# A change to a kernel

A Trainium2 kernel in raw Bass. Each change is traced through the code before it is run; then its result is given, and at the end why.

## The inputs

From the reference program:

~~~python
kernel_name = 'mk_recurrent_d2_jaxref_r4_3d0aa8'
~~~

The reference program's inputs, by name, type and shape:

~~~text
L0_attn_x: float32 [4, 2048, 256]
L0_attn_Ws: float32 [16, 256]
L0_attn_bs: float32 [16]
L0_attn_Wi: float32 [16, 256]
L0_attn_bi: float32 [16]
L0_attn_Wo: float32 [256, 16]
L0_attn_bo: float32 [256]
L0_attn_Wg: float32 [256, 256]
L0_attn_bg: float32 [256]
L0_attn_ln_w: float32 [256]
L0_attn_ln_b: float32 [256]
L0_attn_A: float32 [16, 16]
L0_ffn_Win: float32 [256, 64]
L0_ffn_bin_: float32 [64]
L0_ffn_W1: float32 [64, 16]
L0_ffn_b1: float32 [64, 16]
L0_ffn_W2: float32 [64, 16]
L0_ffn_b2: float32 [64]
L0_ffn_Wout: float32 [64, 256]
L0_ffn_bout: float32 [256]
L1_attn_Wq: float32 [256, 256]
L1_attn_bq: float32 [256]
L1_attn_Wk: float32 [256, 256]
L1_attn_bk: float32 [256]
L1_attn_Wv: float32 [256, 256]
L1_attn_bv: float32 [256]
L1_ffn_wg: float32 [256, 8]
L1_ffn_w1: float32 [8, 256, 1024]
L1_ffn_b1: float32 [8, 1024]
L1_ffn_w2: float32 [8, 1024, 256]
L1_ffn_b2: float32 [8, 256]
~~~

## The kernel

This version passes the check below. Parts that the changes do not touch are left out, as marked.

~~~python
from contextlib import ExitStack
import concourse.bass as bass
from concourse import mybir
P = 128
B, S, D = 4, 2048, 256
KD = D // P
N = B * S
NT = S // P
M, INNER = 64, 16
NR = INNER // 2
NS = 16
GRP = 32
L = 32
NCH = S // L
CPT = P // L
BANK = 512
H, DK = 16, 16
E, TOPK = 8, 2
HID = 1024
HT = HID // P
CAP = TOPK * N // E
NG = N // P
BLK = 4
GRPS = CAP // (BLK * P)
EPS = 1e-5
RANGE_LOG2 = 14
RANGE = float(1 << RANGE_LOG2)
X_SCALE = float(1 << 10)
LEAST = 2.0 ** -40
EXPONENT = 0xFF << 23
SAT = 30.0
# ... lines 32 to 35 left out
ALU = mybir.AluOpType
ACT = mybir.ActivationFunctionType
AX = mybir.AxisListType
C_ID, C_UP, C_ONE, C_IOTA, C_P, C_SAT, C_E = 0, P, 2 * P, 3 * P, 4 * P, 4 * P + 1, 4 * P + 2
C_G = C_E + E
C_ALL = C_G + TOPK * NG
# ... lines 42 to 55 left out
def program(nc, args):
# ... lines 57 to 59 left out
    v.xn3_dram = nc.dram_tensor("xn3_rows", [N, D], F32, kind="Internal").ap()
    v.y_dram = nc.dram_tensor("expert_rows", [TOPK * N, D], F32, kind="Internal").ap()
    stack = ExitStack()
    with stack:
        def sb(name, shape, dt=F32, at=stack):
            return at.enter_context(nc.sbuf_tensor(name, shape, dt))
        v.sem = lambda name: stack.enter_context(nc.semaphore(name))
# ... lines 67 to 100 left out
        with ExitStack() as back:
            v.idx = sb("idx", [P, E * CAP // P + 2 * BLK], I32, at=back)
            v.dst = sb("dst", [P, E * CAP // P + 2 * BLK], I32, at=back)
            v.gate = sb("gate", [P, E * CAP // P + 2 * BLK], at=back)
            route(nc, v)
            experts(nc, v)
        combine(nc, v)
def prepare(nc, v):
    ident, cst = v.ident, v.cst
    with ExitStack() as c:
        def sb(name, shape, dt=F32):
            return c.enter_context(nc.sbuf_tensor(name, shape, dt))
        def psum(name, shape):
            return c.enter_context(nc.psum_tensor(name, shape, F32))
# ... lines 115 to 144 left out
        def load(dst, src):
            loads.append((dst, src))
        load(cst[:, :], v.consts)
        for g in range(B):
# ... lines 149 to 151 left out
            load(ra[r, GRP * g:GRP * g + NS], v.A)
            load(bsi[r, 0:1], v.bs.unsqueeze(1))
            load(bsi[r, 1:2], v.bi.unsqueeze(1))
        for k in range(KD):
            load(woc[:, k, 0:NS], v.Wo[k * P:(k + 1) * P, :])
            load(woc[:, k, NS:NS + 1], v.bo[k * P:(k + 1) * P].unsqueeze(1))
            load(lnwb[:, 0, k:k + 1], v.ln_w[k * P:(k + 1) * P].unsqueeze(1))
            load(lnwb[:, 1, k:k + 1], v.ln_b[k * P:(k + 1) * P].unsqueeze(1))
        for n, w in enumerate((v.Wg, v.Wq, v.Wk, v.Wv)):
            load(big[:, n, :, :], w.rearrange("(k p) d -> p k d", p=P))
        load(win[:, :, :], v.Win.rearrange("(k p) m -> p k m", p=P))
        load(v.wgr[:, :, :], v.wg.rearrange("(k p) e -> p k e", p=P))
        for j in range(2):
# ... lines 165 to 167 left out
            load(w2c[r, :], v.W2[:, NR * j:NR * j + NR])
            load(v.bin2[r, :], v.bin_.unsqueeze(1))
        load(b2f[:, :], v.b2.unsqueeze(1))
        load(v.woa[0:M, :], v.Wout)
        load(v.woa[M:M + 1, :], v.bout.unsqueeze(0))
        load(v.bgate[:, :], v.bg.partition_broadcast(P))
        for n, w in enumerate((v.bq, v.bk, v.bv)):
            load(v.bqkv[:, n, :], w.partition_broadcast(P))
        load(b1r[:, :], v.eb1.rearrange("e (t p) -> (e t) p", p=P))
        NCLEAR = 6
        with nc.Block() as block:
            @block.gpsimd
            def _(pool):
                for n, t in enumerate((rs, ri, ra, bsi, v.wo_pad, zero)):
                    pool.memset(t[:], 0.0).then_inc(cleared, 1)
                    pool.wait_ge(cleared, n + 1)
            @block.sync
            def _(sp):
                sp.wait_ge(cleared, NCLEAR)
                for dst, src in loads:
                    sp.dma_start(dst, src).then_inc(loaded, 16)
                sp.wait_ge(loaded, 16 * len(loads))
            @block.scalar
            def _(act):
                act.wait_ge(cleared, NCLEAR)
                for b in range(B):
                    act.dma_start(v.x_st[:, :, b * D:(b + 1) * D],
                                  v.x[b].rearrange("(t p) d -> p t d", p=P)).then_inc(tables, 16)
                rows = TOPK * N // 16
                for n in range(16):
                    act.dma_start(v.y_dram[n * rows:(n + 1) * rows, :].rearrange("(p r) d -> p (r d)", p=P),
                                  zero[:, :]).then_inc(zeroed, 16)
                act.wait_ge(tables, 16 * B)
                act.wait_ge(zeroed, 16 * 16)
            @block.tensor
            def _(pe):
                pe.wait_ge(loaded, 16 * len(loads))
                for n, m in enumerate((1, 2, 3, 0)):
                    for kd in range(KD):
                        if n >= 2:
                            pe.wait_ge(taken, 2 * (n - 2) + kd + 1)
                        for ke in range(KD):
                            last = pe.transpose(ps[2 * (n % 2) + kd][:, ke * P:(ke + 1) * P],
                                                big[:, m, ke, kd * P:(kd + 1) * P], ident)
                        last.then_inc(turned, 1)
                pe.wait_ge(chain, 1)
                for k in range(KD):
                    last = pe.transpose(ps[4][:, k * P:(k + 1) * P], rs[:, k * P:(k + 1) * P], ident)
                last.then_inc(turned, 1)
                pe.transpose(ps[5][:, 0:P], ra[:, :], ident).then_inc(turned, 1)
                pe.wait_ge(chain, 2)
                for k in range(KD):
                    last = pe.transpose(ps[6][:, k * P:(k + 1) * P], wop[:, k, :], ident)
                last.then_inc(turned, 1)
                pe.transpose(ps[7][:, 0:E * HT], b1r[:, :], ident[0:E * HT, 0:E * HT]).then_inc(turned, 1)
                pe.wait_ge(chain, 3)
                pe.wait_ge(taken, 8)
                for k in range(KD):
                    last = pe.matmul(ps[0][:, 0:1], wu_raw[:, k, :], lnwb[:, 1, k:k + 1],
                                     start=(k == 0), stop=(k == KD - 1))
                last.then_inc(turned, 1)
                for k in range(KD):
                    last = pe.matmul(ps[1][:, 0:D], lnb_b[:, k, :], v.wgate[:, k, :],
                                     start=(k == 0), stop=(k == KD - 1))
                last.then_inc(turned, 1)
                pe.matmul(ps[2][0:M, 0:1], sel[:, :], wbs[:, :], start=True, stop=True).then_inc(turned, 1)
# ... lines 234 to 240 left out
                def linked(ins):
                    done[0] += 1
                    ins.then_inc(link, 1)
                    dve.wait_ge(link, done[0])
# ... lines 245 to 295 left out
def pairs(eng, body):
    with eng.Fori(0, NT // 2 - 1) as i:
        for u in range(2):
            body(i, u, True, True)
    for u in range(2):
        body(NT // 2 - 1, u, u == 0, False)
def tiles(eng, body):
    with eng.Fori(0, NT // 2 - 2) as i:
        for u in range(2):
            body(i, u, 4)
    for i in (NT // 2 - 2, NT // 2 - 1):
        for u in range(2):
            body(i, u, NT - 1 - 2 * i - u)
def mix(nc, v):
    ident = v.ident
    with ExitStack() as c:
        def sb(name, shape, dt=F32):
            return c.enter_context(nc.sbuf_tensor(name, shape, dt))
        def psum(name, shape):
            return c.enter_context(nc.psum_tensor(name, shape, F32))
        sem = v.sem
        NHID = 4
# ... lines 318 to 362 left out
        with nc.Block() as block:
            @block.gpsimd
            def _(pool):
                for s in (q_done,):
                    pool.sem_inc(s, 1)
                for n, (t, value) in enumerate(((gT[M:M + 1, :], 1.0), (mhalf[:, :], -0.5), (eps[:, :], EPS))):
                    pool.memset(t, value).then_inc(open_, 1)
                    pool.wait_ge(open_, n + 1)
                def scales(t):
                    pool.wait_ge(stats, t + 1)
                    pool.tensor_tensor(ta[:, :], mv[:, :, 1], eps[:, :], ALU.add).then_inc(rchain, 1)
                    pool.wait_ge(rchain, 6 * t + 1)
                    pool.tensor_tensor(r1[:, :], ta[:, :], mhalf[:, :], ALU.pow).then_inc(rchain, 1)
                    pool.wait_ge(rchain, 6 * t + 2)
                    pool.tensor_tensor(ta[:, :], mv[:, :, 1], r1[:, :], ALU.mult).then_inc(rchain, 1)
                    pool.wait_ge(rchain, 6 * t + 3)
                    pool.tensor_tensor(ta[:, :], ta[:, :], r1[:, :], ALU.mult).then_inc(rchain, 1)
                    pool.wait_ge(rchain, 6 * t + 4)
                    pool.tensor_tensor(ta[:, :], ta[:, :], eps[:, :], ALU.add).then_inc(rchain, 1)
                    pool.wait_ge(rchain, 6 * t + 5)
                    pool.tensor_tensor(ta[:, :], ta[:, :], mhalf[:, :], ALU.pow).then_inc(rchain, 1)
                    pool.wait_ge(rchain, 6 * t + 6)
                    pool.tensor_tensor(r12[:, :], ta[:, :], r1[:, :], ALU.mult).then_inc(r_ready, 1)
                scales(0)
                def body(i, u, more, two_more):
                    t = 2 * i + u
                    if more:
                        scales(t + 1)
                    pool.wait_ge(sf_ready, t + 1 + 1)
                    xf = xn[u][:, :, :].rearrange("p b d -> p (b d)")
                    pool.tensor_tensor(xf, xf, sf[:, :], ALU.mult).then_inc(xs_ready, 1)
                    pool.wait_ge(xs_ready, t + 1)
                    pool.sem_inc(passed, 1)
                    pool.tensor_tensor(v.x_st[:, t, :], v.x_st[:, t, :], xf, ALU.add).then_inc(q_done, 1)
                pairs(pool, body)
            @block.vector
            def _(dve):
# ... lines 400 to 425 left out
                def body(i, u, more, two_more):
# ... lines 427 to 442 left out
                    dve.sem_inc(passed, 1)
                    dve.tensor_tensor(v.prod_st[:, t, :].rearrange("p (b d) -> p b d", b=B), pG[:, :, :], v.bgate[:, :].unsqueeze(1).broadcast_to([P, B, D]),
                                      ALU.add).then_inc(y_ready, 1)
                    dve.wait_ge(thy_ready, t + 1)
# ... lines 447 to 451 left out
            def _(act):
                for s in (s2_ready, gT_ready, sf_ready):
                    act.sem_inc(s, 1)
                def evac(t, part):
                    act.wait_ge(t_done, 2 * t + part + 1)
                    act.activation((xnT, x2T)[part][:, :, :], pT[:, :, :], ACT.Copy).then_inc(t_evac, 1)
                evac(0, 0)
                evac(0, 1)
                def body(i, u, more, two_more):
                    t = 2 * i + u
                    act.wait_ge(s_done, t + 1)
                    act.wait_ge(hid_ready, 8 * t + 1)
                    act.activation(s2[:, :], pS[:, :], ACT.Identity, bias=v.bin2[:, 0:1]).then_inc(s2_ready, 1)
                    act.wait_ge(hid_used, 8 * t + 8 + 1)
                    act.wait_ge(z_done, t + 1)
                    act.activation(gT[0:M, :], pGU[0:M, :], ACT.Identity, bias=v.gconst[:, 0:1]).then_inc(gT_ready, 1)
                    if more:
                        evac(t + 1, 0)
                    act.wait_ge(y_ready, t + 1 + 1)
                    act.sem_inc(passed, 1)
                    act.activation(v.prod_st[:, t, :], v.prod_st[:, t, :], ACT.Tanh, scale=0.5).then_inc(thy_ready, 1)
                    if more:
                        evac(t + 1, 1)
                    act.wait_ge(z_done, t + 1 + 1)
                    act.wait_ge(q_done, t + 1)
                    act.wait_ge(p_done, t + 1)
                    act.activation(sf[:, :], pZ[:, :, :].rearrange("p b d -> p (b d)"), ACT.Silu).then_inc(sf_ready, 1)
                pairs(act, body)
            @block.tensor
            def _(pe):
                for s in (hid_used, z_done):
                    pe.sem_inc(s, 1)
                pe.wait_ge(open_, 3)
                def turn(t, part, src, ready):
                    pe.wait_ge(ready, t + 1)
                    pe.wait_ge(t_evac, 2 * t + part)
                    for k in range(KD):
                        for b in range(B):
                            last = pe.transpose(pT[:, k, b * P:(b + 1) * P], src[:, b, k * P:(k + 1) * P], ident)
                    last.then_inc(t_done, 1)
                turn(0, 0, xn[0], xn_ready)
                turn(0, 1, x2, x2_ready)
                def body(i, u, more, two_more):
                    t = 2 * i + u
                    pe.wait_ge(t_evac, 2 * t + 1)
                    pe.wait_ge(s2_ready, t + 1)
                    for k in range(KD):
                        last = pe.matmul(pS[:, :], v.win2[:, k, :], xnT[:, k, :], start=(k == 0), stop=(k == KD - 1))
                    last.then_inc(s_done, 1)
                    pe.wait_ge(t_evac, 2 * t + 2)
                    pe.wait_ge(gT_ready, t + 1)
                    for b in range(B):
                        for k in range(KD):
                            last = pe.matmul(pGU[GRP * b:GRP * b + GRP, 0:P], v.wu[:, k, GRP * b:GRP * b + GRP],
                                             x2T[:, k, b * P:(b + 1) * P], start=(k == 0), stop=(k == KD - 1))
                    last.then_inc(u_done, 1)
                    pe.wait_ge(y_ready, t + 1)
                    for b in range(B):
                        for k in range(KD):
                            last = pe.matmul(pG[:, b, :], x2T[:, k, b * P:(b + 1) * P], v.wgate[:, k, :],
                                             start=(k == 0), stop=(k == KD - 1))
                    last.then_inc(g_done, 1)
                    pe.wait_ge(u_evac, t + 1)
                    for r in range(NR):
                        pe.wait_ge(hid_ready, 8 * t + r + 1 + 1)
                        pe.matmul(pGU[0:M, :], v.dsum[:, r, :], hid[r % NHID][:, :], start=(r == 0),
                                  stop=(r == NR - 1)).then_inc(hid_used, 1)
                    if more:
                        turn(t + 1, 0, xn[1 - u], xn_ready)
                    pe.wait_ge(gT_ready, t + 1 + 1)
                    pe.wait_ge(sf_ready, t + 1)
                    for b in range(B):
                        last = pe.matmul(pZ[:, b, :], gT[:, b * P:(b + 1) * P], v.woa[:, :], start=True, stop=True)
                    last.then_inc(z_done, 1)
                    if more:
                        turn(t + 1, 1, x2, x2_ready)
                pairs(pe, body)
def recur(nc, v):
    with ExitStack() as c:
        sem = v.sem
        ends = c.enter_context(nc.sbuf_tensor("r_ends", [P, NCH], F32))
        diff = c.enter_context(nc.sbuf_tensor("r_diff", [P, NCH], F32))
        differs = c.enter_context(nc.sbuf_tensor("r_differs", [P, 1], F32))
        flag = c.enter_context(nc.sbuf_tensor("r_flag", [1, 1], I32))
        pr = c.enter_context(nc.psum_tensor("r_p", [P, L, NCH], F32))
        pf = c.enter_context(nc.psum_tensor("r_pf", [P, BANK], F32))
        STEPS = BANK // NCH
# ... lines 539 to 544 left out
        with nc.Block() as block:
            @block.tensor
            def _(pe):
                def sweep(n, first=False):
                    pe.wait_ge(state, L * n)
                    for q in range(L // STEPS):
                        ins = pe.matmul(pr[:, q * STEPS:(q + 1) * STEPS, :].rearrange("p l c -> p (l c)"), v.ident,
                                        v.u_st[:, q * STEPS:(q + 1) * STEPS, :].rearrange("p l c -> p (l c)"),
                                        start=True, stop=False, skip_group_check=True)
                        if q == 0 and first:
                            ins.then_inc(summed, 1)
                        elif q == 0:
                            pe.matmul(pr[:, 0, 1:NCH], v.at_blk[:, :], v.h_st[:, L - 1, 0:NCH - 1],
                                      start=False, stop=True, skip_group_check=True).then_inc(summed, 1)
                    for l in range(1, L):
                        pe.wait_ge(state, L * n + l)
                        pe.matmul(pr[:, l, :], v.at_blk[:, :], v.h_st[:, l - 1, :],
                                  start=False, stop=True, skip_group_check=True).then_inc(summed, 1)
                sweep(0, first=True)
                sweep(1)
                pe.wait_ge(compared, 2)
                pe.matmul(pf[0:1, 0:1], differs[:, :], v.ones[:, 0:1], start=True, stop=True).then_inc(counted, 1)
                pe.wait_ge(flagged, 1)
                again = pe.value_load(flag[0:1, 0:1], min_val=0, max_val=P)
                with pe.If(again > 0):
                    with pe.Fori(2, NCH + 1) as n:
                        sweep(n)
                pe.nop()
            @block.scalar
            def _(act):
                def sweep(n):
                    for l in range(L):
                        act.wait_ge(summed, L * n + l + 1)
                        act.activation(v.h_st[:, l, :], pr[:, l, :], ACT.Tanh,
                                       bias=v.u_bias[:, 0:1]).then_inc(state, 1)
                sweep(0)
                act.wait_ge(saved, 1)
                sweep(1)
                act.wait_ge(flagged, 1)
                again = act.value_load(flag[0:1, 0:1], min_val=0, max_val=P)
                with act.If(again > 0):
                    with act.Fori(2, NCH + 1) as n:
                        sweep(n)
                act.nop()
            @block.vector
            def _(dve):
                dve.wait_ge(state, L)
                dve.tensor_copy(ends[:, :], v.h_st[:, L - 1, :]).then_inc(saved, 1)
                dve.wait_ge(saved, 1)
                dve.wait_ge(state, 2 * L)
                dve.tensor_tensor(diff[:, :], v.h_st[:, L - 1, :], ends[:, :], ALU.not_equal).then_inc(compared, 1)
                dve.wait_ge(compared, 1)
                dve.tensor_reduce(differs[:, :], diff[:, :], AX.X, ALU.max).then_inc(compared, 1)
                dve.wait_ge(counted, 1)
                dve.tensor_copy(flag[0:1, 0:1], pf[0:1, 0:1]).then_inc(flagged, 1)
def attend(nc, v):
    ident = v.ident
    NP = B * (B + 1) // 2
    PAIR0 = [0, 4, 7, 9]
    PV = 2 * B - 1
    with ExitStack() as c:
        def sb(name, shape, dt=F32):
            return c.enter_context(nc.sbuf_tensor(name, shape, dt))
        def psum(name, shape):
            return c.enter_context(nc.psum_tensor(name, shape, F32))
# ... lines 610 to 667 left out
        SM = 6
        def steps_through(t):
            return PV * (t + 1) + PV + 1
        def spread(ap, n):
            return ap.unsqueeze(1).broadcast_to([P, n, ap.shape[1]])
        with nc.Block() as block:
            @block.sync
            def _(sp):
                for s in xn_out:
                    sp.sem_inc(s, 16)
                rows = v.xn3_dram.rearrange("(b t p) d -> t p b d", b=B, p=P)
                with sp.Fori(0, NT // 2) as i:
                    for u in range(2):
                        t = 2 * i + u
                        sp.wait_ge(xn_ready, t + 1)
                        sp.dma_start(rows[t], xn[u][:, :, :]).then_inc(xn_out[u], 16)
                for u in range(2):
                    sp.wait_ge(xn_out[u], 16 * NT // 2 + 16)
            @block.gpsimd
            def _(pool):
                pool.sem_inc(pv_step, PV + 1)
                for n, (t, value) in enumerate(((mhalf[:, :], -0.5), (eps[:, :], EPS))):
                    pool.memset(t, value).then_inc(open_, 1)
                    pool.wait_ge(open_, n + 1)
                def scale(t):
                    pool.wait_ge(stats, t + 1)
                    pool.tensor_tensor(ta[:, :], mv[:, :, 1], eps[:, :], ALU.add).then_inc(rchain, 1)
                    pool.wait_ge(rchain, t + 1)
                    pool.tensor_tensor(r1[:, :], ta[:, :], mhalf[:, :], ALU.pow).then_inc(r_ready, 1)
                for t in range(3):
                    scale(t)
                def body(i, u, left):
                    t = 2 * i + u
                    n = 0
                    pool.wait_ge(att_ready, t + 1)
                    for j in range(B):
                        w = B - j
                        a = att[u][:, j, j:B, :].unsqueeze(3).broadcast_to([P, w, H, DK])
                        row = vv[u][:, j, :].rearrange("p (h d) -> p h d", d=DK).unsqueeze(1).broadcast_to([P, w, H, DK])
                        o = v.prod_st[:, t, j * D:B * D]
                        part = o if j == 0 else pv[:, 0:w, :].rearrange("p i d -> p (i d)")
                        if n:
                            pool.wait_ge(pv_step, steps_through(t - 1) + n)
                            pool.sem_inc(passed, 1)
                        pool.tensor_tensor(part.rearrange("p (i h d) -> p i h d", i=w, h=H), a, row,
                                           ALU.mult).then_inc(pv_step, 1)
                        n += 1
                        if j:
                            pool.wait_ge(pv_step, steps_through(t - 1) + n)
                            pool.sem_inc(passed, 1)
                            pool.tensor_tensor(o, o, part, ALU.add).then_inc(pv_step, 1)
                            n += 1
                        if j == 1 and left >= 3:
                            scale(t + 3)
                tiles(pool, body)
            @block.vector
# ... lines 724 to 758 left out
                def normalise(t, u, stores):
                    dve.wait_ge(r_ready, t + 1)
                    dve.wait_ge(xn_out[u], 16 * stores + 16)
                    for b in range(B):
                        last = dve.tensor_scalar(xn[u][:, b, :], v.x_st[:, t, b * D:(b + 1) * D],
                                                 mv[:, b, 0:1], r1[:, b:b + 1], ALU.subtract, ALU.mult)
                    last.then_inc(xn_ready, 1)
# ... lines 766 to 809 left out
            def _(act):
                for s in (l_evac, v_evac):
                    act.sem_inc(s, 1)
                def states(t, u, reused=True):
                    if reused:
                        act.wait_ge(o_done, t - 1)
                        act.sem_inc(passed, 1)
                    act.activation(hs[u][:, :, :], v.h_st[:, :, bass.ts(t, CPT)].rearrange("p l c -> p c l"),
                                   ACT.Copy).then_inc(hs_ready, 1)
                def take(dst, src, done, evac, t):
                    act.wait_ge(done, t + 1)
                    act.activation(dst[:, :, :], src[:, :, :], ACT.Copy).then_inc(evac, 1)
                def take_qk(t, u, reused=True):
                    if reused:
                        act.wait_ge(sm, SM * (t - 1) + 1)
                    take(q, pY, q_done, q_evac, t)
                    take(k[u], pX, k_done, k_evac, t)
                def take_v(t, u, reused=True):
                    if reused:
                        act.wait_ge(pv_step, steps_through(t - 2))
                    take(vv[u], pY, v_done, v_evac, t)
                    act.wait_ge(l_done, t + 1)
                    act.sem_inc(passed, 1)
                    act.activation(v.logit_st[:, :, t, :], pL[:, 0:B * E].rearrange("p (b e) -> p b e", e=E),
                                   ACT.Copy).then_inc(l_evac, 1)
                states(0, 0, reused=False)
                states(1, 1, reused=False)
                take(xnT, pT, t_done, t_evac, 0)
                states(2, 0)
                take_qk(0, 0, reused=False)
                take_v(0, 0, reused=False)
                take(xnT, pT, t_done, t_evac, 1)
                take_qk(1, 1)
                def body(i, u, left):
                    t = 2 * i + u
                    act.wait_ge(ex_in, t + 1)
                    act.activation(ex[:, :, :, :], ex[:, :, :, :], ACT.Exp).then_inc(ex_out, 1)
                    if left >= 1:
                        take_v(t + 1, 1 - u)
                    if left >= 3:
                        states(t + 3, 1 - u)
                    if left >= 2:
                        take(xnT, pT, t_done, t_evac, t + 2)
                        take_qk(t + 2, u)
                tiles(act, body)
            @block.tensor
            def _(pe):
                def output(t, u):
                    pe.wait_ge(hs_ready, t + 1)
                    for n in range(2):
                        last = pe.matmul(pX[:, 2 * n:2 * n + 2, :].rearrange("p b d -> p (b d)"),
                                         hs[u][:, :, :].rearrange("p c l -> p (c l)"),
                                         v.wo_pad[:, 2 * n:2 * n + 2, :].rearrange("p b d -> p (b d)"),
                                         start=True, stop=True)
                    last.then_inc(o_done, 1)
                def turn(t, u):
                    pe.wait_ge(xn_ready, t + 1)
                    for kk in range(KD):
                        for b in range(B):
                            last = pe.transpose(pT[:, kk, b * P:(b + 1) * P], xn[u][:, b, kk * P:(kk + 1) * P], ident)
                    last.then_inc(t_done, 1)
# ... lines 871 to 906 left out
def route(nc, v):
    W = NG * E
    K2 = TOPK * NG
    with ExitStack() as c:
        def sb(name, shape, dt=F32):
            return c.enter_context(nc.sbuf_tensor(name, shape, dt))
# ... lines 913 to 919 left out
        before = sb("d_before", [P, E, K2])
# ... lines 921 to 932 left out
        NB = 4
# ... lines 934 to 940 left out
        pin = c.enter_context(nc.psum_tensor("d_pin", [P, TOPK, BANK], F32))
        ptot = c.enter_context(nc.psum_tensor("d_ptot", [P, TOPK, BANK], F32))
        ptab = c.enter_context(nc.psum_tensor("d_ptab", [P, BANK], F32))
# ... lines 944 to 951 left out
        lg = v.logit_st[:, :, :, :].rearrange("p b t e -> p (b t) e")
        expert = v.cst[:, C_E:C_E + E].unsqueeze(1).broadcast_to([P, NG, E])
        def each(ap):
            return ap.unsqueeze(2).broadcast_to([P, NG, E])
        with nc.Block() as block:
            @block.vector
            def _(dve):
                done = [0]
                def linked(ins):
                    done[0] += 1
                    ins.then_inc(link, 1)
                    dve.wait_ge(link, done[0])
# ... lines 964 to 1028 left out
            def _(act):
                act.wait_ge(e_in, 1)
                act.activation(ee[:, :], dl[:, :], ACT.Exp).then_inc(e_out, 1)
            @block.tensor
            def _(pe):
                for s in one_used:
                    pe.sem_inc(s, 1)
                for k in range(TOPK):
                    pe.wait_ge(hot_ready, k + 1)
                    oh = hot[:, k, :, :].rearrange("p g e -> p (g e)")
                    pe.matmul(pin[:, k, :], v.cst[:, C_UP:C_UP + P], oh, start=True, stop=True)
                    pe.matmul(ptot[:, k, :], v.ones, oh, start=True, stop=True).then_inc(counts, 1)
                pe.wait_ge(link, 1)
                pe.matmul(ptab[:, 0:2 * P], v.ident, zero[:, :], start=True, stop=False, skip_group_check=True)
                with pe.Fori(0, K2 // NB) as i:
                    for u in range(NB):
                        pe.wait_ge(one_ready, NB * i + u + 1)
                        pe.matmul(ptab[:, 0:2 * P], ohl[u][:, :], val[u][:, :, :].rearrange("p a b -> p (a b)"),
                                  start=False, stop=False, skip_group_check=True).then_inc(one_used[u], 1)
                pe.matmul(ptab[:, 0:2 * P], v.ident, zero[:, :], start=False, stop=True,
                          skip_group_check=True).then_inc(table, 1)
def experts(nc, v):
    with ExitStack() as c:
        def sb(name, shape, dt=F32):
            return c.enter_context(nc.sbuf_tensor(name, shape, dt))
        def psum(name, shape):
            return c.enter_context(nc.psum_tensor(name, shape, F32))
        sem = v.sem
        W = BLK * P
        HALF = KD * HID
# ... lines 1059 to 1064 left out
        most3 = sb("e_most3", [3, 1])
        diag = sb("e_diag", [3, 3])
        bound = sb("e_bound", [P, 3])
        power = sb("e_power", [P, 3], I32)
        scale = [sb(f"e_scale{n}", [P, 3], I32) for n in range(2)]
        h_scale = [sb(f"e_h_scale{n}", [P, 1]) for n in range(2)]
        y_scale = [sb(f"e_y_scale{n}", [P, 1]) for n in range(2)]
        b1c = [sb(f"e_b1c{n}", [P, HT]) for n in range(2)]
        b2b = [v.logit_st[:, :, :, :].rearrange("p b t e -> p (b t e)")[:, n * D:(n + 1) * D] for n in range(2)]
        icol = [sb(f"e_icol{n}", [P, BLK], I32) for n in range(2)]
        dcol = [sb(f"e_dcol{n}", [P, BLK], I32) for n in range(2)]
        gcol = [sb(f"e_gcol{n}", [P, BLK]) for n in range(2)]
        xg = [sb(f"e_xg{n}", [P, BLK, D]) for n in range(2)]
        x_hi = sb("e_x_hi", [P, KD, W], F16)
        x_lo = sb("e_x_lo", [P, KD, W], F16)
        h_all = [sb(f"e_h_all{n}", [P, W]) for n in range(2)]
        h_hi = sb("e_h_hi", [P, HT, W], F16)
        h_lo = sb("e_h_lo", [P, HT, W], F16)
        yo = [sb(f"e_yo{n}", [P, BLK, D]) for n in range(2)]
        pT = psum("e_pT", [P, KD, BANK])
        NPH = 4
        pH = [psum(f"e_pH{n}", [P, BANK]) for n in range(NPH)]
        pY = psum("e_pY", [P, BLK, D])
        passed = sem("e_passed")
        w1_in = sem("e_w1_in")
        w2_in = sem("e_w2_in")
        w1_hi_ready = sem("e_w1_hi_ready")
        w1_lo_ready = sem("e_w1_lo_ready")
        w2_hi_ready = sem("e_w2_hi_ready")
        w2_lo_ready = sem("e_w2_lo_ready")
        b2_in = [sem(f"e_b2_in{n}") for n in range(2)]
        most_ready = sem("e_most_ready")
        most_turned = sem("e_most_turned")
        diag_ready = sem("e_diag_ready")
        most_spread = sem("e_most_spread")
        step = sem("e_step")
        scales_ready = sem("e_scales_ready")
        icols = sem("e_icols")
        gcols = sem("e_gcols")
        x_in = [sem(f"e_x_in{n}") for n in range(2)]
        t_done = sem("e_t_done")
        x_hi_ready = sem("e_x_hi_ready")
        x_lo_ready = sem("e_x_lo_ready")
        h_done = sem("e_h_done")
        h_ready = sem("e_h_ready")
        odd_ready = sem("e_odd_ready")
        h_lo_ready = sem("e_h_lo_ready")
        y_done = sem("e_y_done")
        yb_ready = sem("e_yb_ready")
        yo_ready = sem("e_yo_ready")
        y_out = [sem(f"e_y_out{n}") for n in range(2)]
        NGR = E * GRPS
        STEPS = 8
        def groups(eng, body):
            with eng.Fori(0, E // 2) as ep:
                for eu in range(2):
                    for g in range(GRPS):
                        e = 2 * ep + eu
                        body(e, eu, g, GRPS * e + g)
        with nc.Block() as block:
            @block.sync
            def _(sp):
                w1_v = v.ew1.rearrange("e (k p) h -> e p k h", p=P)
                w2_v = v.ew2.rearrange("e (t p) d -> e p t d", p=P)
                def load_w1(e):
                    sp.dma_start(raw[:, 0, :].rearrange("p (k h) -> p k h", k=KD), w1_v[e]).then_inc(w1_in, 16)
                def load_w2(e):
                    sp.dma_start(raw[:, 1, :].rearrange("p (t d) -> p t d", t=HT), w2_v[e]).then_inc(w2_in, 16)
                def follow(e, source):
                    sp.wait_ge(w1_hi_ready, e + 1)
                    sp.wait_ge(w1_lo_ready, e + 1)
                    load_w1(source)
                    sp.wait_ge(w2_hi_ready, HT * (e + 1))
                    sp.wait_ge(w2_lo_ready, HT * (e + 1))
                    load_w2(source)
                load_w1(0)
                load_w2(0)
                sp.dma_start(b2b[1], v.eb2[1].partition_broadcast(P)).then_inc(b2_in[1], 16)
                with sp.Fori(0, E // 2 - 1) as ep:
                    for eu in range(2):
                        e = 2 * ep + eu
                        follow(e, e + 1)
                        sp.wait_ge(yb_ready, GRPS * (e + 1) + 1)
                        sp.dma_start(b2b[eu], v.eb2[e + 2].partition_broadcast(P)).then_inc(b2_in[eu], 16)
                follow(E - 2, E - 1)
                follow(E - 1, E - 1)
                sp.wait_ge(w1_in, 16 * (E + 1))
                sp.wait_ge(w2_in, 16 * (E + 1))
            @block.gpsimd
            def _(pool):
                pool.dma_start(b2b[0], v.eb2[0].partition_broadcast(P)).then_inc(y_out[1], 16)
                def gather(n, u):
                    pool.wait_ge(icols, n + 1)
                    pool.sem_inc(passed, 1)
                    for q in range(BLK):
                        pool.indirect_dma_start(xg[u][:, q, :], None, v.xn3_dram,
                                                bass.IndirectOffsetOnAxis(icol[u][:, q:q + 1], axis=0),
                                                bounds_check=N - 1, oob_is_err=False).then_inc(x_in[u], 16)
                for u in range(2):
                    gather(u, u)
                with pool.Fori(0, NGR // 2) as i:
                    for u in range(2):
                        gather(2 * i + u + 2, u)
                        pool.wait_ge(yo_ready, 2 * i + u + 1)
                        pool.sem_inc(passed, 1)
                        for q in range(BLK):
                            pool.indirect_dma_start(
                                v.y_dram, bass.IndirectOffsetOnAxis(dcol[u][:, q:q + 1], axis=0), yo[u][:, q, :], None,
                                bounds_check=TOPK * N - 1, oob_is_err=False).then_inc(y_out[u], 16)
                for u in range(2):
                    pool.wait_ge(y_out[u], 16 * BLK * NGR // 2 + 16 * u)
                    pool.wait_ge(x_in[u], 16 * BLK * (NGR // 2 + 1))
            @block.vector
            def _(dve):
                dve.sem_inc(h_lo_ready, 1)
                dve.sem_inc(yb_ready, 1)
                dve.sem_inc(b2_in[0], 16)
                def take_icol(n, u):
                    dve.tensor_copy(icol[u][:, :], v.idx[:, bass.ts(n, BLK)]).then_inc(icols, 1)
                def take_gcol(n, u):
                    dve.tensor_copy(dcol[u][:, :], v.dst[:, bass.ts(n, BLK)])
                    dve.tensor_copy(gcol[u][:, :], v.gate[:, bass.ts(n, BLK)]).then_inc(gcols, 1)
                def largest(e, eu):
                    dve.wait_ge(w1_in, 16 * (e + 1))
                    dve.wait_ge(w2_in, 16 * (e + 1))
                    dve.sem_inc(passed, 1)
                    dve.tensor_copy(b1c[eu][:, :], v.b1t[:, bass.ts(e, HT)]).then_inc(step, 1)
                    dve.tensor_reduce(most[:, 0:2], raw[:, :, :], AX.X, ALU.max, apply_absolute_value=True)
                    dve.wait_ge(step, STEPS * e + 1)
                    dve.tensor_reduce(most[:, 2:3], b1c[eu][:, :], AX.X, ALU.max,
                                      apply_absolute_value=True).then_inc(most_ready, 1)
                def largest_of_all(e):
                    dve.wait_ge(most_turned, e + 1)
                    dve.tensor_reduce(most3[:, :], pT[0:3, 0, 0:P], AX.X, ALU.max).then_inc(step, 1)
                    dve.wait_ge(step, STEPS * e + 2)
                    dve.tensor_scalar(diag[:, :], v.ident[0:3, 0:3], most3[:, 0:1], None,
                                      ALU.mult).then_inc(diag_ready, 1)
                def scales(e, eu):
                    dve.wait_ge(most_spread, e + 1)
                    dve.sem_inc(passed, 1)
                    dve.tensor_copy(bound[:, :], pT[:, 1, 0:3]).then_inc(step, 1)
                    dve.wait_ge(step, STEPS * e + 3)
                    dve.scalar_tensor_tensor(bound[:, 2:3], bound[:, 0:1], float(D), bound[:, 2:3],
                                             ALU.mult, ALU.add).then_inc(step, 1)
                    dve.wait_ge(step, STEPS * e + 4)
                    dve.tensor_scalar(bound[:, :], bound[:, :], LEAST, None, ALU.max).then_inc(step, 1)
                    dve.wait_ge(step, STEPS * e + 5)
                    dve.tensor_scalar(power[:, :], bound[:, :].bitcast(I32), EXPONENT, None,
                                      ALU.bitwise_and).then_inc(step, 1)
                    dve.wait_ge(step, STEPS * e + 6)
                    dve.tensor_scalar(scale[eu][:, :], power[:, :], -1.0, float((127 + 127 + RANGE_LOG2) << 23),
                                      ALU.mult, ALU.add).then_inc(step, 1)
                    dve.wait_ge(step, STEPS * e + 7)
                    two = power[:, :].bitcast(F32)
                    s = scale[eu][:, :].bitcast(F32)
                    dve.tensor_scalar(h_scale[eu][:, :], two[:, 0:1], s[:, 2:3], 1.0 / (RANGE * X_SCALE),
                                      ALU.mult, ALU.mult)
                    dve.tensor_scalar(y_scale[eu][:, :], two[:, 1:2], two[:, 2:3], 1.0 / (RANGE * RANGE),
                                      ALU.mult, ALU.mult)
                    dve.tensor_scalar(b1c[eu][:, :], b1c[eu][:, :], s[:, 2:3], None, ALU.mult).then_inc(step, 1)
                    dve.wait_ge(step, STEPS * e + STEPS)
                    dve.sem_inc(scales_ready, 1)
                def lower_w1(e, eu):
                    dve.wait_ge(w1_hi_ready, e + 1)
                    dve.scalar_tensor_tensor(w1_lo[:, :, :].rearrange("p k h -> p (k h)"), raw[:, 0, :],
                                             scale[eu][:, 0:1].bitcast(F32),
                                             w1_hi[:, :, :].rearrange("p k h -> p (k h)"),
                                             ALU.mult, ALU.subtract).then_inc(w1_lo_ready, 1)
                def lower_w2(e, eu, h):
                    dve.wait_ge(w2_hi_ready, HT * e + h + 1)
                    dve.scalar_tensor_tensor(w2_lo[:, h, :], raw[:, 1, h * D:(h + 1) * D],
                                             scale[eu][:, 1:2].bitcast(F32), w2_hi[:, h, :],
                                             ALU.mult, ALU.subtract).then_inc(w2_lo_ready, 1)
                def x_lower(n):
                    dve.wait_ge(x_hi_ready, n + 1)
                    dve.sem_inc(passed, 1)
                    dve.scalar_tensor_tensor(x_lo[:, :, :], pT[:, :, :], X_SCALE, x_hi[:, :, :],
                                             ALU.mult, ALU.subtract).then_inc(x_lo_ready, 1)
                take_icol(0, 0)
                take_icol(1, 1)
                take_gcol(0, 0)
                largest(0, 0)
                largest_of_all(0)
                scales(0, 0)
                lower_w1(0, 0)
                x_lower(0)
                def body(e, eu, g, n):
                    u = g % 2
                    for h in range(HT):
                        dve.wait_ge(h_ready, HT * n + h + 1 + 1)
                        if h % 2:
                            dve.sem_inc(passed, 1)
                            dve.tensor_copy(h_hi[:, h, :], h_all[1][:, :]).then_inc(odd_ready, 1)
                            dve.wait_ge(odd_ready, HT // 2 * n + h // 2 + 1)
                        dve.tensor_tensor(h_lo[:, h, :], h_all[h % 2][:, :], h_hi[:, h, :],
                                          ALU.subtract).then_inc(h_lo_ready, 1)
                        if g == 0:
                            lower_w2(e, eu, h)
                        if g == 2 and h == 1:
                            largest_of_all(e + 1)
                        if g == 2 and h == 3:
                            scales(e + 1, 1 - eu)
                    x_lower(n + 1)
                    take_icol(n + 2, u)
                    if g == 1:
                        largest(e + 1, 1 - eu)
                    elif g == GRPS - 1:
                        lower_w1(e + 1, 1 - eu)
                    if u == 0:
                        dve.wait_ge(y_out[1], 8 * BLK * n + 16)
                    else:
                        dve.wait_ge(y_out[0], 8 * BLK * (n + 1))
                    take_gcol(n + 1, 1 - u)
                    dve.wait_ge(y_done, n + 1)
                    if g == 0:
                        dve.wait_ge(b2_in[eu], 8 * (e - eu) + 16)
                    dve.scalar_tensor_tensor(yo[u][:, :, :], pY[:, :, :], y_scale[eu][:, 0:1],
                                             b2b[eu].unsqueeze(1).broadcast_to([P, BLK, D]),
                                             ALU.mult, ALU.add).then_inc(yb_ready, 1)
                groups(dve, body)
            @block.scalar
            def _(act):
                act.sem_inc(h_ready, 1)
                def upper_w1(e, eu):
                    act.wait_ge(scales_ready, e + 1)
                    act.sem_inc(passed, 1)
                    act.activation(w1_hi[:, :, :].rearrange("p k h -> p (k h)"), raw[:, 0, :], ACT.Copy,
                                   scale=scale[eu][:, 0:1].bitcast(F32)).then_inc(w1_hi_ready, 1)
                def upper_w2(eu, h):
                    act.activation(w2_hi[:, h, :], raw[:, 1, h * D:(h + 1) * D], ACT.Copy,
                                   scale=scale[eu][:, 1:2].bitcast(F32)).then_inc(w2_hi_ready, 1)
                def x_upper(n):
                    act.wait_ge(t_done, n + 1)
                    act.activation(x_hi[:, :, :], pT[:, :, :], ACT.Copy, scale=X_SCALE).then_inc(x_hi_ready, 1)
                upper_w1(0, 0)
                x_upper(0)
                def body(e, eu, g, n):
                    u = g % 2
                    for h in range(HT):
                        act.wait_ge(h_done, HT * n + h + 1)
                        act.wait_ge(h_lo_ready, HT * n + max(h - 1, 0) + 1)
                        for dst in (h_all[h % 2][:, :], h_hi[:, h, :])[0:2 - h % 2]:
                            last = act.activation(dst, pH[h % NPH][:, :], ACT.Relu, bias=b1c[eu][:, h:h + 1],
                                                  scale=h_scale[eu][:, 0:1])
                        last.then_inc(h_ready, 1)
                        if g == 0:
                            upper_w2(eu, h)
                    x_upper(n + 1)
                    if g == GRPS - 1:
                        upper_w1(e + 1, 1 - eu)
                    act.wait_ge(gcols, n + 1)
                    act.wait_ge(yb_ready, n + 1 + 1)
                    for q in range(BLK):
                        last = act.activation(yo[u][:, q, :], yo[u][:, q, :], ACT.Copy, scale=gcol[u][:, q:q + 1])
                    last.then_inc(yo_ready, 1)
                groups(act, body)
            @block.tensor
            def _(pe):
                def turn(u, uses):
                    pe.wait_ge(x_in[u], 16 * BLK * uses)
                    for k in range(KD):
                        for q in range(BLK):
                            last = pe.transpose(pT[:, k, q * P:(q + 1) * P], xg[u][:, q, k * P:(k + 1) * P], v.ident)
                    last.then_inc(t_done, 1)
                def turn_most(e):
                    pe.wait_ge(most_ready, e + 1)
                    pe.transpose(pT[0:3, 0, 0:P], most[:, :], v.ident).then_inc(most_turned, 1)
                def spread_most(e):
                    pe.wait_ge(diag_ready, e + 1)
                    pe.matmul(pT[:, 1, 0:3], v.ones[0:3, :], diag[:, :], start=True, stop=True).then_inc(most_spread, 1)
                turn_most(0)
                spread_most(0)
                pe.wait_ge(scales_ready, 1)
                turn(0, 1)
                def body(e, eu, g, n):
                    u = g % 2
                    if g == 0:
                        pe.wait_ge(w1_lo_ready, e + 1)
                        pe.sem_inc(passed, 1)
                    pe.wait_ge(x_lo_ready, n + 1)
                    for h in range(HT):
                        pe.wait_ge(h_ready, HT * n + max(h - NPH + 1, 0) + 1)
                        rows = slice(h * P, (h + 1) * P)
                        for k in range(KD):
                            pe.matmul(pH[h % NPH][:, :], w1_hi[:, k, rows], x_hi[:, k, :], start=(k == 0), stop=False)
                            pe.matmul(pH[h % NPH][:, :], w1_hi[:, k, rows], x_lo[:, k, :], start=False, stop=False)
                            last = pe.matmul(pH[h % NPH][:, :], w1_lo[:, k, rows], x_hi[:, k, :],
                                             start=False, stop=(k == KD - 1))
                        last.then_inc(h_done, 1)
                        if g == 2 and h == 0:
                            turn_most(e + 1)
                        if g == 2 and h == 2:
                            spread_most(e + 1)
                    if g == 2:
                        pe.wait_ge(scales_ready, e + 2)
                    turn(1 - u, 2 * e + (g + 1) // 2 + 1)
                    pe.wait_ge(yb_ready, n + 1)
                    for q in range(BLK):
                        cols = slice(q * P, (q + 1) * P)
                        for h in range(HT):
                            if q == 0:
                                if g == 0:
                                    pe.wait_ge(w2_lo_ready, HT * e + h + 1)
                                    pe.sem_inc(passed, 1)
                                pe.wait_ge(h_lo_ready, HT * n + h + 1 + 1)
                            pe.matmul(pY[:, q, :], h_hi[:, h, cols], w2_hi[:, h, :], start=(h == 0), stop=False)
                            pe.matmul(pY[:, q, :], h_hi[:, h, cols], w2_lo[:, h, :], start=False, stop=False)
                            last = pe.matmul(pY[:, q, :], h_lo[:, h, cols], w2_hi[:, h, :],
                                             start=False, stop=(h == HT - 1))
                    last.then_inc(y_done, 1)
                groups(pe, body)
def combine(nc, v):
    with ExitStack() as c:
        def sb(name, shape, dt=F32):
            return c.enter_context(nc.sbuf_tensor(name, shape, dt))
        sem = v.sem
        ya = [sb(f"f_ya{n}", [P, B * D]) for n in range(2)]
        yb = [sb(f"f_yb{n}", [P, B * D]) for n in range(2)]
        o = [sb(f"f_o{n}", [P, B * D]) for n in range(2)]
        y_in = [sem(f"f_y_in{n}") for n in range(2)]
        sum_ready = sem("f_sum_ready")
        silu_ready = sem("f_silu_ready")
        sg_ready = sem("f_sg_ready")
        o_ready = sem("f_o_ready")
        o_out = [sem(f"f_o_out{n}") for n in range(2)]
        with nc.Block() as block:
            @block.sync
            def _(sp):
                for s in o_out:
                    sp.sem_inc(s, 16)
                rows = v.y_dram.rearrange("(k b t p) d -> t k p b d", k=TOPK, b=B, p=P)
                dst = v.out.rearrange("b (t p) d -> t p b d", p=P)
                def load(t, u):
                    for k, y in enumerate((ya[u], yb[u])):
                        sp.dma_start(y[:, :].rearrange("p (b d) -> p b d", b=B), rows[t, k]).then_inc(y_in[u], 16)
                load(0, 0)
                load(1, 1)
                def body(i, u, more, two_more):
                    t = 2 * i + u
                    sp.wait_ge(o_ready, t + 1)
                    sp.dma_start(dst[t], o[u][:, :].rearrange("p (b d) -> p b d", b=B)).then_inc(o_out[u], 16)
                    if two_more:
                        load(t + 2, u)
                pairs(sp, body)
                for u in range(2):
                    sp.wait_ge(o_out[u], 16 * NT // 2 + 16)
            @block.vector
            def _(dve):
                def add(t, u, uses):
                    dve.wait_ge(y_in[u], 32 * uses)
                    dve.tensor_tensor(ya[u][:, :], ya[u][:, :], yb[u][:, :], ALU.add).then_inc(sum_ready, 1)
                add(0, 0, 1)
                def body(i, u, more, two_more):
                    t = 2 * i + u
                    if more:
                        add(t + 1, 1 - u, i + u + 1)
                    dve.wait_ge(silu_ready, t + 1)
                    dve.wait_ge(o_out[u], 16 * i + 16)
                    dve.tensor_tensor(o[u][:, :], ya[u][:, :], v.prod_st[:, t, :], ALU.mult).then_inc(sg_ready, 1)
                    dve.wait_ge(sg_ready, t + 1)
                    dve.tensor_tensor(o[u][:, :], o[u][:, :], v.x_st[:, t, :], ALU.add).then_inc(o_ready, 1)
                pairs(dve, body)
            @block.scalar
            def _(act):
                def body(i, u, more, two_more):
                    act.wait_ge(sum_ready, 2 * i + u + 1)
                    act.activation(ya[u][:, :], ya[u][:, :], ACT.Silu).then_inc(silu_ready, 1)
                pairs(act, body)
def kernel(**inputs):
    import numpy as np
    import concourse.bacc as bacc
    from concourse.bass_utils import run_bass_kernel_spmd
    nc = bacc.Bacc("TRN2", target_bir_lowering=False, num_devices=1)
    order = ["L0_attn_x", "L0_attn_Ws", "L0_attn_bs", "L0_attn_Wi", "L0_attn_bi", "L0_attn_Wo", "L0_attn_bo",
             "L0_attn_Wg", "L0_attn_bg", "L0_attn_ln_w", "L0_attn_ln_b", "L0_attn_A", "L0_ffn_Win", "L0_ffn_bin_",
             "L0_ffn_W1", "L0_ffn_b1", "L0_ffn_W2", "L0_ffn_b2", "L0_ffn_Wout", "L0_ffn_bout", "L1_attn_Wq",
             "L1_attn_bq", "L1_attn_Wk", "L1_attn_bk", "L1_attn_Wv", "L1_attn_bv", "L1_ffn_wg", "L1_ffn_w1",
             "L1_ffn_b1", "L1_ffn_w2", "L1_ffn_b2"]
    arrays = {"constants": constants()}
    for name in order:
        arrays[name] = np.ascontiguousarray(inputs[name])
    args = [nc.dram_tensor(n, a.shape, mybir.dt.from_np(a.dtype), kind="ExternalInput").ap()
            for n, a in arrays.items()]
    out = nc.dram_tensor("out", (B, S, D), F32, kind="ExternalOutput").ap()
    program(nc, [*args, out])
    r = run_bass_kernel_spmd(nc, [arrays], core_ids=[0])
    return r.results[0]["out"]
~~~

## The check

Each version is built for the chip and then run in the instruction-level simulator with its race detector on. The run must end, and the outputs must be finite and agree with the reference within bounds. A version can fail by a data race, a semaphore race, a deadlock, NaN or inf, wrong values, a read of memory that it has not written, or a refusal by the build. The simulator fills memory that was never written with NaN and refuses most reads of bytes that still belong to an earlier tile.

## Change 1, to the kernel above

~~~diff
--- before.py
+++ after.py
@@ -1262,12 +1262,12 @@
                             lower_w2(e, eu, h)
                         if g == 2 and h == 1:
                             largest_of_all(e + 1)
-                        if g == 2 and h == 3:
-                            scales(e + 1, 1 - eu)
                     x_lower(n + 1)
                     take_icol(n + 2, u)
                     if g == 1:
                         largest(e + 1, 1 - eu)
+                    elif g == 2:
+                        scales(e + 1, 1 - eu)
                     elif g == GRPS - 1:
                         lower_w1(e + 1, 1 - eu)
                     if u == 0:
@@ -1281,6 +1281,11 @@
                     dve.scalar_tensor_tensor(yo[u][:, :, :], pY[:, :, :], y_scale[eu][:, 0:1],
                                              b2b[eu].unsqueeze(1).broadcast_to([P, BLK, D]),
                                              ALU.mult, ALU.add).then_inc(yb_ready, 1)
+                    dve.wait_ge(gcols, n + 1)
+                    dve.wait_ge(yb_ready, n + 1 + 1)
+                    dve.tensor_tensor(yo[u][:, :, :], yo[u][:, :, :],
+                                      gcol[u][:, :].unsqueeze(2).broadcast_to([P, BLK, D]),
+                                      ALU.mult).then_inc(yo_ready, 1)
                 groups(dve, body)
             @block.scalar
             def _(act):
@@ -1312,11 +1317,6 @@
                     x_upper(n + 1)
                     if g == GRPS - 1:
                         upper_w1(e + 1, 1 - eu)
-                    act.wait_ge(gcols, n + 1)
-                    act.wait_ge(yb_ready, n + 1 + 1)
-                    for q in range(BLK):
-                        last = act.activation(yo[u][:, q, :], yo[u][:, q, :], ACT.Copy, scale=gcol[u][:, q:q + 1])
-                    last.then_inc(yo_ready, 1)
                 groups(act, body)
             @block.tensor
             def _(pe):
@@ -1353,9 +1353,9 @@
                         last.then_inc(h_done, 1)
                         if g == 2 and h == 0:
                             turn_most(e + 1)
-                        if g == 2 and h == 2:
-                            spread_most(e + 1)
                     if g == 2:
+                        pe.wait_ge(diag_ready, e + 2)
+                    elif g == 3:
                         pe.wait_ge(scales_ready, e + 2)
                     turn(1 - u, 2 * e + (g + 1) // 2 + 1)
                     pe.wait_ge(yb_ready, n + 1)
@@ -1371,6 +1371,9 @@
                             pe.matmul(pY[:, q, :], h_hi[:, h, cols], w2_lo[:, h, :], start=False, stop=False)
                             last = pe.matmul(pY[:, q, :], h_lo[:, h, cols], w2_hi[:, h, :],
                                              start=False, stop=(h == HT - 1))
+                        if g == 2 and q == 1:
+                            pe.wait_ge(x_lo_ready, n + 2)
+                            spread_most(e + 1)
                     last.then_inc(y_done, 1)
                 groups(pe, body)
 def combine(nc, v):
~~~

### Trace

1. Hunks in order.
- DVE body: `scales(e + 1, 1 - eu)` moves from `h == 3` of g == 2 to after `x_lower(n + 1)` and `take_icol(n + 2, u)`. It touches pT bank 1, `bound`, `power`, `scale`, `h_scale`, `y_scale`, `b1c`, `step`, `most_spread`, `scales_ready`.
- DVE body end: waits on `gcols` and `yb_ready`, then an in-place multiply of `yo[u]` by `gcol[u]`, raising `yo_ready`.
- ACT body end: the same two waits and four gate activations go.
- PE body: `spread_most` leaves `h == 2`; g == 2 waits `diag_ready` before `turn`; g == 3 waits `scales_ready`.
- PE Y loop: after q == 1 of g == 2, it waits `x_lo_ready, n + 2`, then runs `spread_most(e + 1)`.

2. Constants: CAP = 2*8192/8 = 2048, GRPS = 2048/512 = 4, HT = 8, NGR = 32. Hence `GRPS - 1` is 3 and the elif chain g == 1, 2, 3 has distinct arms. `step` gets 1 from `largest` (g == 1), 1 from `largest_of_all` (g == 2, h == 1) and 6 from `scales`, total 8 = STEPS. The order is unchanged, so for e + 1 = 1 the waits at 8+1 through 8+8 meet the intended increments.

3. PE, n = 2 (e = 0, g = 2). `x_lo_ready >= 3` says x_lower(2) has read pT. `turn_most(1)` writes pT[0:3, 0, 0:P] at h == 0. DVE's `largest_of_all(1)` reads it, raises `step`, waits for that, and only then issues the `diag` write. PE waits `diag_ready >= 2` before `turn(1, 2)` overwrites both pT banks. Could the turn destroy the maxima before they are read? No: the `diag` increment follows the completed reduction.

4. Could the turn destroy the spread, as the old order would have needed `scales_ready` here? The spread is no longer in pT at this point. x group 3 is transposed and `t_done` becomes 4. ACT's `x_upper(3)` raises `x_hi_ready` to 4; DVE's `x_lower(3)` raises `x_lo_ready` to 4. PE after q == 1 waits `x_lo_ready >= n + 2 = 4`, so both readers of bank 1 are finished when `pT[:, 1, 0:3]` is written. ACT next reads pT in `x_upper(4)`, which needs `t_done >= 5`.

5. The next pT write is `turn` in n = 3. Before it stands `pe.wait_ge(scales_ready, e + 2)` = 2. The prologue gives 1 and `scales(1, 1)` gives the second, after its copy out of pT bank 1 and the `step >= 16` wait. H matmuls of n = 3 write pH only. Thus no write/read overlap on bank 1. At e = 7 the same waits become 9 for `scales_ready` and `diag_ready`; eight body calls plus the prologue supply them. `most_ready` also reaches 9, and `follow(E - 1, E - 1)` supplies w1_in and w2_in 16*9.

6. Is there a cycle? At n = 2 PE needs `diag_ready`, which DVE reaches at h == 1 after `most_turned` and one odd step; these need only H results. PE then turns, runs q = 0 after all `h_lo_ready`, runs q = 1, and waits for `x_lo_ready`. DVE reaches `x_lower(3)` after its h loop, with no `y_done` wait ahead of it. DVE then blocks on `most_spread` in `scales`; PE supplies it without waiting for anything later on DVE. PE continues q = 2, 3, raises `y_done`, and DVE goes on. The pair does not wait on itself. A middle trip, n = 18 (e = 4), wants `diag_ready` 6, `x_lo_ready` 20 and `most_spread` 6, each produced at the same place.

7. Accumulation bits: pY is 4*256 fp32 = 4 KiB, so q 0, 1 fill one bank and q 2, 3 the next. The spread falls after q == 1 has issued its stop matmul, and lies in pT's bank. Its `start=True` clears bits only in its own bank under the Trainium skill's PSUM page. `last` after the loop is still the q == 3 matmul, so `y_done` covers all of pY.

8. Moved `scales` writes parity 1 - eu. ACT's last reads of `h_scale[1-eu]` and `b1c[1-eu]` were in expert e - 1, completed before the h_ready counts DVE has consumed. `upper_w1(e + 1)` at g == 3 waits `scales_ready, e + 2`, so ACT reads the new values later, including in the next expert's H evacuation. ACT at g == 3 cannot block DVE's g == 2 work.

9. New multiply, n = 0: `yb_ready` starts at 1, the preceding `scalar_tensor_tensor` makes it 2, and the wait wants n + 1 + 1 = 2. This is a completion wait for the same-engine read-after-write, which the Trainium skill's Vector page requires rather than trusting DRAIN. `gcols >= 1` was met by `take_gcol(0, 0)`; at n = 31 it wants 32, with 33 already issued. `gcol[u]` for n was written in body n - 1. Its shape [128,4,1] broadcasts to [128,4,256]; both inputs are SBUF fp32 beginning at partition 0, and the output coincides element for element.

10. Is `gcol` or `yo` overwritten while in use? Body n = 2 waits `y_out[1] >= 80` = 16 + 64, scatter 1 complete, before rewriting `gcol[1]` and `dcol[1]`. Body 1 waits `y_out[0] >= 64`, so scatter 0 is out before body 2 writes `yo[0]`. Scatter 31 is drained by the Pool waits. `yo_ready` rises once per body, and Pool expects 2*i + u + 1. The unsignalled `dcol` copy precedes the `gcol` copy on DVE, and the retained `gcols` wait stands before `yo_ready`.

11. Removing ACT's waits also removed its `yb_ready` fence, which implied `y_done`. Can ACT overwrite `h_hi` or `w2_hi` while PE still multiplies Y of n? ACT in n + 1 first waits `h_done >= 8*(n+1) + 1`, incremented by an H matmul issued after every Y matmul of n. The Trainium skill's PSUM page says matmuls start and complete in program order. That closes `h_hi` and, for g == 0, `upper_w2`. For `h_all[0]`, `h_lo_ready >= 8*(n+1) + 1` with its seed of 1 means all eight subtractions of n are over; that also frees `h_all[1]`.

12. `w1_hi` is rewritten in `upper_w1` at g == 3, after h_done for h = 7 and `t_done` for the next turn, so PE's readers are past. `b2b[eu]` reloads upon `yb_ready >= 4*(e+1) + 1`; the new multiply does not read it. The `x_in` counts for `turn` and the gathers are unchanged: Pool's iteration n - 1 needs `icols` n + 2 and `yo_ready` n, both produced in DVE body n - 1, before DVE body n waits on that scatter.

13. Semaphore ownership: `yo_ready` is now raised by DVE alone, `gcols` and `yb_ready` still by DVE alone, `most_spread` by PE alone. No wait gains a second source. The idx, dst and gate padding accesses at n = 32, 33 are as before, and no buffer is added.

14. Forecast: no fault is found. The riskiest new access is the spread into pT bank 1 amid Y work; it is closed on the front by `pe.wait_ge(x_lo_ready, n + 2)` and on the back by the g == 3 `scales_ready` wait. The removed ACT fence is replaced by `h_done`. The gate product is the same fp32 multiplication, so the values should agree.

Verdict before the run: it passes the check (chance of passing: 91 in 100).

### Result

The version passed the check.

## Why change 1 passed

A near version failed with a data race:

~~~text
PsumBankConflict: PSUM bank conflict (core 0): PE WRITE(e_pT) and the earlier DVE READ(e_pT) both use PSUM bank 0, partitions 0-31, and nothing orders them: the earlier instruction is DVE instruction #1451 and engine PE is only synchronized with DVE instructions through #1450.
Prior Instruction I-3755 : DVE TensorReduce wait:S[e_most_turned]>=R[DVE_tmp_3705] out=[dt.float32@e_most3_set:[[1, 3], [1, 1]]] in=[dt.float32@e_pT_set:[[1024, 3], [1, 128]]] op=AluOpType.max axis=AxisListType.X  update:S[e_step]++1
[cut]
~~~

From that version to this one:

~~~diff
--- before.py
+++ after.py
@@ -1282,4 +1282,5 @@
                                              b2b[eu].unsqueeze(1).broadcast_to([P, BLK, D]),
                                              ALU.mult, ALU.add).then_inc(yb_ready, 1)
+                    dve.wait_ge(gcols, n + 1)
                     dve.wait_ge(yb_ready, n + 1 + 1)
                     dve.tensor_tensor(yo[u][:, :, :], yo[u][:, :, :],
@@ -1353,5 +1354,7 @@
                         if g == 2 and h == 0:
                             turn_most(e + 1)
-                    if g == GRPS - 1:
+                    if g == 2:
+                        pe.wait_ge(diag_ready, e + 2)
+                    elif g == 3:
                         pe.wait_ge(scales_ready, e + 2)
                     turn(1 - u, 2 * e + (g + 1) // 2 + 1)
~~~

The fragile place is bank 0 of `pT` at g == 2. `turn_most(e + 1)` puts the maxima there, DVE's `largest_of_all` reads them, and `turn` then writes the next x group over them. The moved `scales` no longer gives PE a fence at that point; `pe.wait_ge(diag_ready, e + 2)` does. DVE waits for the reduction's `step` increment before it issues the `diag` write, so `diag_ready` implies that the read is over.

The near version waited only at `if g == GRPS - 1:`, so at g == 2 `turn` ran with no such wait. Its message names I-3755, the TensorReduce into `e_most3` from `e_pT`, and a PE write of bank 0, likely a transpose in `turn`. PE's last H wait, `h_ready` at h == 7, reaches through ACT only to DVE's subtraction at h == 1, the instruction just before the reduction. That fits "through #1450" against #1451.

The rule comes from the message and from the skill's PSUM page: two engines on one bank and quadrant need an order. Bank 1 is closed by `pe.wait_ge(x_lo_ready, n + 2)` before the spread and by `scales_ready` at g == 3 after it. The added `gcols` wait is not what this message shows; what its absence does alone is not run.

On a chip. No chip run of this version is shown, and a pass in the simulator leaves that open.

The trace in hindsight. The forecast was right. Step 3 decided it: it asked whether `turn` could destroy the maxima before they are read and closed that with `diag_ready >= 2`, the very wait whose absence made the near version fail. Recounted: `step` 1 + 1 + 6 = 8, `t_done` 4 after body 2, `y_out[1]` 16 + 64 = 80, `gcols` 33 by the end of body 31, and 6, 20 and 6 at n = 18. Step 14 ranks the bank 1 spread as riskiest, while the near version broke on bank 0. The pass settles for the checker the doubts about a cycle (step 6) and the removed ACT fence (step 11). No step rested on left-out lines.

To carry over. When a wait is moved later because its producer moved, list every PSUM bank that the wait also guarded, and check that each later overwrite still waits on an increment that follows the last read by the other engine.
